# Top-64 attention, MLP, then full attention, with projections and residuals

A Trainium2 kernel in raw Bass, and a series of changes to it. Each change is traced through the code, then its result is given.

The kernel runs a projection, a top-64 attention, an output projection with residual, an MLP, another projection, a full attention and a last projection, one after the other. In `attention_top` each of 8 heads takes 18 pairs of 128-query tiles: the tensor engine forms scores in the five banks of `ps_s`, and the scalar engine copies them into one of four slots of `scores_all`. The vector engine takes the eight largest of each of 64 chunks, finds the 64th largest per row, and `hand_on` passes on the threshold and the maximum, with a branch for doubtful rows. `penalty` on the scalar engine, a subtraction on gpsimd and `exponentials` turn each tile into masked probabilities in `probs[0]` or `probs[1]`; the tensor engine transposes these through `ps_t` and weighs the values into `ps_o`, a bank that also holds the added quadrants and a flag column. Semaphores that count tiles, pairs and transposed groups order the engines.

## The inputs

The reference program's inputs, by name, type and shape:

~~~text
x: float32 [2, 256, 48, 48]
L0_conv_Wq: float32 [256, 256]
L0_conv_bq: float32 [256]
L0_conv_Wk: float32 [256, 256]
L0_conv_bk: float32 [256]
L0_conv_Wv: float32 [256, 256]
L0_conv_bv: float32 [256]
L0_conv_Wo: float32 [256, 256]
L0_conv_bo: float32 [256]
L0_conv_W1: float32 [1024, 256]
L0_conv_b1: float32 [1024]
L0_conv_g1: float32 [1024]
L0_conv_be1: float32 [1024]
L0_conv_W2: float32 [256, 1024]
L0_conv_b2: float32 [256]
L0_conv_g2: float32 [256]
L0_conv_be2: float32 [256]
L1_conv_g: float32 [1, 256, 1, 1]
L1_conv_w_qkv: float32 [768, 256]
L1_conv_w_out: float32 [256, 256]
L1_conv_b_out: float32 [256]
~~~

## The kernel

This version passes the check below. Parts that the changes do not touch are left out, as marked.

~~~python
from contextlib import ExitStack
import numpy as np
import concourse.bass as bass
from concourse import mybir
F32 = mybir.dt.float32
F32R = mybir.dt.float32r
I32 = mybir.dt.int32
ALU = mybir.AluOpType
ACT = mybir.ActivationFunctionType
AX = mybir.AxisListType
P = 128
B, C, N = 2, 256, 48 * 48
KC = C // P
HEADS, D = 8, 32
MLP = 1024
MT = MLP // P
TOPK = 64
BN_EPS = 1e-5
SCALE = float(D) ** -0.5
BANK = 512
PAIR = 2 * P
PAIRS = N // PAIR
MCH = N // P
ALL_PAIRS = B * HEADS * PAIRS
CHUNK = 36
CHUNKS = N // CHUNK
KEEP = 3
REST = 8
ROUNDS = TOPK // 8
LOWEST = -3.0e38
STEEP = 2.0 ** 60
SCOLS = [(c, min(BANK, N - c)) for c in range(0, N, BANK)]
TGROUPS = [(m, min(4, MCH - m)) for m in range(0, MCH, 4)]
NTG = len(TGROUPS)
def cols(start, n):
    return slice(start, start + n) if isinstance(start, int) else bass.ds(start, n)
class Tally:
    semaphore = None
def wait_alone(engine, semaphore, value):
    engine.wait_ge(semaphore, value)
    engine.sem_inc(Tally.semaphore, 1)
def constants(nc, ctx):
    sb = lambda name, shape, dt=F32: ctx.enter_context(nc.sbuf_tensor(name, shape, dt))
# ... lines 44 to 48 left out
    made = ctx.enter_context(nc.semaphore("constants_made"))
    Tally.semaphore = ctx.enter_context(nc.semaphore("waits_alone"))
    with nc.Block() as block:
        @block.gpsimd
        def _(pool):
            pool.memset(k["ident"][:, :], 0.0).then_inc(made, 1)
            pool.wait_ge(made, 1)
            pool.affine_select(out=k["ident"][:, :], in_=k["ident"][:, :], compare_op=ALU.not_equal,
                               fill=1.0, base=0, pattern=[[-1, P]],
                               channel_multiplier=1).then_inc(made, 1)
        @block.vector
        def _(dve):
            dve.memset(k["ones"][:, :], 1.0)
            dve.wait_ge(made, 2)
            for quadrant in range(4):
                rows = slice(D * quadrant, D * quadrant + D)
                dve.tensor_copy(k["add_up"][rows, :], k["ident"][rows, rows])
    return k
def project_heads(nc, xs, w_q, w_k, w_v, q_parts, k_parts, v_all, x=None, biases=None):
    CW = BANK
    NCH = B * N // CW
    ctx = ExitStack()
    with ctx:
        layer = "p0_" if biases else "p1_"
        sb = lambda name, shape, dt=F32: ctx.enter_context(nc.sbuf_tensor(layer + name, shape, dt))
        sem = lambda name: ctx.enter_context(nc.semaphore(layer + name))
        SLOTS = 4
# ... lines 76 to 78 left out
        ps = [ctx.enter_context(nc.psum_tensor(f"{layer}ps{n}", [P, BANK], F32)) for n in range(SLOTS)]
        ps_v = [ctx.enter_context(nc.psum_tensor(f"{layer}ps_v{n}", [P, C], F32)) for n in range(2)]
# ... lines 81 to 132 left out
        def _(act):
            if biases:
                act.wait_ge(bias_loaded, 48)
            for n, (c, t, oc) in enumerate(pieces):
                act.wait_ge(qk_done, n + 1)
                if n >= SLOTS:
                    act.wait_ge(stored[n % SLOTS], 32 * (n // SLOTS))
                if biases:
                    act.activation(high[n % SLOTS][:, :], ps[n % SLOTS][:, :], ACT.Identity,
                                   bias=bias[:, t, oc:oc + 1]).then_inc(high_ready, 1)
                else:
                    act.activation(high[n % SLOTS][:, :], ps[n % SLOTS][:, :], ACT.Copy).then_inc(high_ready, 1)
        @block.vector
        def _(dve):
            if biases:
                dve.wait_ge(bias_loaded, 48)
            for n, (c, t, oc) in enumerate(pieces):
                dve.wait_ge(high_ready, n + 1)
                high_n = high[n % SLOTS][:, :].bitcast(F32)
                if biases:
                    dve.scalar_tensor_tensor(rest[n % SLOTS][:, :], ps[n % SLOTS][:, :], bias[:, t, oc:oc + 1], high_n,
                                             ALU.add, ALU.subtract).then_inc(rest_ready, 1)
                else:
                    dve.tensor_tensor(rest[n % SLOTS][:, :], ps[n % SLOTS][:, :], high_n,
                                      ALU.subtract).then_inc(rest_ready, 1)
                dve.wait_ge(v_done, n + 1)
                if biases:
                    dve.tensor_tensor(v_all[:, n, :], ps_v[n % 2][:, :], bias_v[:, :], ALU.add).then_inc(v_kept, 1)
                else:
                    dve.tensor_copy(v_all[:, n, :], ps_v[n % 2][:, :]).then_inc(v_kept, 1)
HEAD_TILES = B * MCH
AHEAD_Q = 3
# ... lines 165 to 173 left out
def attention_top(nc, cst, q_parts, k_parts, v_all, o_all):
    ctx = ExitStack()
    with ctx:
        sb = lambda name, shape, dt=F32: ctx.enter_context(nc.sbuf_tensor("a_" + name, shape, dt))
        sem = lambda name: ctx.enter_context(nc.semaphore("a_" + name))
# ... lines 179 to 193 left out
        sums = sb("sums", [P, 2])
        one_by_sum = [sb(f"one_by_sum{n}", [P, 2]) for n in range(2)]
        parts = sb("parts", [P, PAIR])
        ps_s = ctx.enter_context(nc.psum_tensor("a_ps_s", [P, 5 * BANK], F32))
        ps_t = [ctx.enter_context(nc.psum_tensor(f"a_ps_t{n}", [P, BANK], F32)) for n in range(2)]
        ps_o = ctx.enter_context(nc.psum_tensor("a_ps_o", [P, BANK], F32))
        O_COL, FLAG_COL = PAIR, PAIR + 2 * D
        k_loaded, v_ready = [sem(f"k_loaded{b}") for b in range(B)], sem("v_ready")
        q_loaded = [sem(f"q_loaded{n}") for n in range(AHEAD_Q)]
        buffers_set = sem("buffers_set")
        scores_done, scores_kept = sem("scores_done"), sem("scores_kept")
        tops_taken, dve_order = sem("tops_taken"), sem("dve_order")
        beyond_ready, beyond_counted, any_ready = sem("beyond_ready"), sem("beyond_counted"), sem("any_ready")
        kth_ready = sem("kth_ready")
        penalty_ready, masked_ready, probs_ready = sem("penalty_ready"), sem("masked_ready"), sem("probs_ready")
        turned, turned_kept = sem("turned"), sem("turned_kept")
        weighed, parts_ready, added, o_kept = sem("weighed"), sem("parts_ready"), sem("added"), sem("o_kept")
        inverse_ready = sem("inverse_ready")
        HEAD_PAIRS = B * PAIRS
        block = ctx.enter_context(nc.Block())
        @block.sync
        def _(sync):
            for b in range(B):
                load_key_parts(sync, k_stack, k_parts, 0, b, k_loaded[b])
                if b == 0:
                    for pair in range(AHEAD_Q):
                        load_query_parts(sync, q_ring, q_parts, 0, pair, q_loaded)
            def per_head(h, h_next):
                for pair in range(HEAD_PAIRS):
                    sync.wait_ge(scores_done, h * HEAD_TILES + 2 * pair + 2)
                    then = pair + AHEAD_Q
                    load_query_parts(sync, q_ring, q_parts, h if then < HEAD_PAIRS else h_next,
                                     then % HEAD_PAIRS, q_loaded)
                    if pair % PAIRS == PAIRS - 1:
                        b = pair // PAIRS
                        load_key_parts(sync, k_stack, k_parts, h_next, b, k_loaded[b])
            with sync.Fori(0, HEADS - 1) as h:
                per_head(h, h + 1)
            per_head(HEADS - 1, HEADS - 1)
            for n in range(AHEAD_Q):
                sync.wait_ge(q_loaded[n], 32 * (HEADS * HEAD_PAIRS // AHEAD_Q + 1))
            for b in range(B):
                sync.wait_ge(k_loaded[b], 64 * (HEADS + 1))
        @block.tensor
        def _(pe):
            pe.sem_inc(parts_ready, 1)
            pe.sem_inc(o_kept, 1)
            def score(s, h, tile, first=False):
                ahead, s = divmod(s, HEAD_TILES)
                b, pair = s // MCH, s // 2
                if s % 2 == 0:
                    pe.wait_ge(q_loaded[pair % AHEAD_Q],
                               (h + ahead) * (32 * HEAD_PAIRS // AHEAD_Q) + 32 * (pair // AHEAD_Q + 1))
                if s % MCH == 0:
                    pe.wait_ge(k_loaded[b], (h + ahead) * 64 + 64)
                if not first:
                    pe.wait_ge(scores_kept, tile)
                for c, n in SCOLS:
                    last = pe.matmul(ps_s[:, c:c + n], q_ring[pair % AHEAD_Q][:, P * (s % 2):P * (s % 2) + P],
                                     k_stack[b][:, c:c + n], start=True, stop=True)
                last.then_inc(scores_done, 1)
            def turn(s, g):
                m0, n = TGROUPS[g]
                for m in range(n):
                    last = pe.transpose(ps_t[(NTG * s + g) % 2][:, P * m:P * m + P],
                                        probs[s % 2][:, P * (m0 + m):P * (m0 + m) + P], cst["ident"][:, :])
                last.then_inc(turned, 1)
            def weigh(s, g, tile):
                pe.wait_ge(turned_kept, tile * NTG + g + 1)
                m0, n = TGROUPS[g]
                for m in range(m0, m0 + n):
                    rows = slice(D * (m % 4), D * (m % 4) + D)
                    last = pe.matmul(ps_o[rows, P * (s % 2):P * (s % 2) + P], v_s[s // MCH][:, m, :], probs_t[:, m, :],
                                     start=m < 4, stop=m + 4 >= MCH)
                if g == NTG - 1:
                    last.then_inc(weighed, 1)
            def count_beyond(pair):
                pe.wait_ge(beyond_ready, pair + 1)
                for u in range(2):
                    last = pe.matmul(ps_o[0:1, FLAG_COL:FLAG_COL + 1], beyond[:, u:u + 1], cst["ones"][:, 0:1],
                                     start=u == 0, stop=u == 1)
                last.then_inc(beyond_counted, 1)
            def add_quadrants(pair):
                pe.wait_ge(parts_ready, pair + 2)
                pe.wait_ge(o_kept, pair + 1)
                for u in range(2):
                    last = pe.matmul(ps_o[:, O_COL + D * u:O_COL + D * u + D], parts[:, P * u:P * u + P],
                                     cst["add_up"][:, :], start=True, stop=True)
                last.then_inc(added, 1)
            score(0, 0, 0, first=True)
            for s in range(1, 5):
                score(s, 0, s)
            count_beyond(0)
            with pe.Fori(0, HEADS) as h:
                for p in range(HEAD_PAIRS):
                    pair, tile, s = h * HEAD_PAIRS + p, h * HEAD_TILES + 2 * p, 2 * p
                    pe.wait_ge(probs_ready, tile + 1)
                    turn(s, 0)
                    turn(s, 1)
                    score(s + 5, h, tile + 5)
                    if p % PAIRS == 0:
                        pe.wait_ge(v_ready, h * B + p // PAIRS + 1)
                    pe.wait_ge(parts_ready, pair + 1)
                    for g in range(NTG):
                        weigh(s, g, tile)
                        if g + 2 < NTG:
                            turn(s, g + 2)
                        if g == 3:
                            score(s + 6, h, tile + 6)
                            pe.wait_ge(probs_ready, tile + 2)
                            turn(s + 1, 0)
                    turn(s + 1, 1)
                    for g in range(NTG):
                        weigh(s + 1, g, tile + 1)
                        if g + 2 < NTG:
                            turn(s + 1, g + 2)
                    add_quadrants(pair)
                    count_beyond(pair + 1)
        @block.scalar
        def _(act):
            def keep_scores(s, tile):
                act.wait_ge(scores_done, tile + 1)
                act.activation(scores_all[:, s % 4, :], ps_s[:, 0:N], ACT.Copy).then_inc(scores_kept, 1)
            def exponentials(s, tile, parity):
                act.wait_ge(masked_ready, tile + 1)
                act.activation(probs[s % 2][:, :], probs[s % 2][:, :], ACT.Exp, scale=SCALE,
                               bias=minus_max[parity][:, s % 2:s % 2 + 1], accum_out=sums[:, s % 2:s % 2 + 1]
                               ).then_inc(probs_ready, 1)
            def keep_turned(s, g, tile):
                m0, n = TGROUPS[g]
                act.wait_ge(turned, tile * NTG + g + 1)
                act.activation(probs_t[:, m0:m0 + n, :],
                               ps_t[(NTG * s + g) % 2][:, 0:n * P].rearrange("p (m q) -> p m q", q=P),
                               ACT.Copy).then_inc(turned_kept, 1)
            def penalty(u, parity):
                act.activation(probs[u][:, :], scores_all[:, 2 * parity + u, :], ACT.Relu, scale=-STEEP,
                               bias=steep_kth[parity][:, u:u + 1]).then_inc(penalty_ready, 1)
            def keep_any(pair):
                act.wait_ge(beyond_counted, pair + 1)
                act.activation(any_missed[:, :].bitcast(F32), ps_o[0:1, FLAG_COL:FLAG_COL + 1],
                               ACT.Copy).then_inc(any_ready, 1)
            for s in range(4):
                keep_scores(s, s)
            keep_any(0)
            act.wait_ge(kth_ready, 1)
            for u in range(2):
                penalty(u, 0)
            with act.Fori(0, HEADS) as h:
                for p in range(HEAD_PAIRS):
                    pair, tile, s, parity = h * HEAD_PAIRS + p, h * HEAD_TILES + 2 * p, 2 * p, p % 2
                    exponentials(s, tile, parity)
                    keep_scores(s + 4, tile + 4)
                    keep_turned(s, 0, tile)
                    keep_turned(s, 1, tile)
                    exponentials(s + 1, tile + 1, parity)
                    keep_turned(s, 2, tile)
                    keep_scores(s + 5, tile + 5)
                    for g in range(3, NTG):
                        keep_turned(s, g, tile)
                    for g in range(NTG):
                        keep_turned(s + 1, g, tile + 1)
                    act.wait_ge(weighed, tile + MCH + 3)
                    act.activation(parts[:, :], ps_o[:, 0:PAIR], ACT.Copy).then_inc(parts_ready, 1)
                    keep_any(pair + 1)
                    act.wait_ge(inverse_ready, pair + 1)
                    act.wait_ge(added, pair + 1)
                    for u in range(2):
                        last = act.activation(o_all[:, s + u, cols(h * D, D)], ps_o[:, O_COL + D * u:O_COL + D * u + D],
                                              ACT.Identity, scale=one_by_sum[parity][:, u:u + 1])
                    last.then_inc(o_kept, 1)
                    act.wait_ge(kth_ready, pair + 2)
                    for u in range(2):
                        penalty(u, 1 - parity)
        @block.gpsimd
        def _(pool):
            pool.sem_inc(weighed, MCH + 1)
            with pool.Fori(0, HEADS) as h:
                for p in range(HEAD_PAIRS):
                    tile = h * HEAD_TILES + 2 * p
                    if p % PAIRS == 0:
                        b = p // PAIRS
                        wait_alone(pool, weighed, h * HEAD_TILES + b * MCH + 1)
                        pool.tensor_copy(v_s[b][:, :, :],
                                         v_all[:, b * MCH:b * MCH + MCH, cols(h * D, D)]).then_inc(v_ready, 1)
                    for u in range(2):
                        pool.wait_ge(penalty_ready, tile + u + 1)
                        pool.tensor_tensor(probs[u][:, :], scores_all[:, 2 * (p % 2) + u, :], probs[u][:, :],
                                           ALU.subtract).then_inc(masked_ready, 1)
        @block.vector
        def _(dve):
            at = {"n": 0}
            def counted(instruction):
                at["n"] += 1
                instruction.then_inc(dve_order, 1)
                return at["n"]
            after = lambda n: dve.wait_ge(dve_order, n)
            def chunk_tops(tile, s, between=lambda c: None):
                wait_alone(dve, scores_kept, tile + 1)
                for c in range(CHUNKS):
                    last = dve.max(top8[:, s % 2, c, :], scores_all[:, s % 4, CHUNK * c:CHUNK * c + CHUNK])
                    if c < CHUNKS - 1:
                        between(c)
                last.then_inc(tops_taken, 1)
# ... lines 397 to 425 left out
            def mark_beyond(c):
                if c == 1:
                    after(at["n"])
                    counted(dve.tensor_reduce(beyond[:, :], missed[:, :, :], AX.X, ALU.max))
                if c == 3:
                    after(at["n"])
                    dve.tensor_tensor(beyond[:, :], beyond[:, :], best[:, :, TOPK - 1],
                                      ALU.is_gt).then_inc(beyond_ready, 1)
            def hand_on(pair, parity):
                dve.sem_clear(dve_order)
                wait_alone(dve, any_ready, pair + 1)
                doubtful = dve.value_load(any_missed[0:1, 0:1], min_val=0, max_val=0x44000000)
                with dve.If(doubtful > 0):
                    for u in range(2):
                        dve.tensor_scalar(scratch[:, :], scores_all[:, 2 * parity + u, :],
                                          best[:, u, TOPK - 1:TOPK], None, ALU.is_gt, ALU.add,
                                          accum_out=above[:, u:u + 1])
# ... lines 443 to 449 left out
                    with dve.If(again > 0):
                        with dve.Fori(0, 2) as u:
                            dve.tensor_copy(scratch[:, :], scores_all[:, cols(u + 2 * parity, 1), :])
                            with dve.Fori(0, ROUNDS) as r:
                                dve.drain()
                                dve.max(eight[:, :], scratch[:, :])
                                dve.drain()
                                dve.tensor_copy(best[:, cols(u, 1), cols(r * 8, 8)], eight[:, :])
                                dve.match_replace(scratch[:, :], eight[:, :], scratch[:, :], LOWEST)
                            dve.drain()
                    dve.drain()
                dve.tensor_scalar(steep_kth[parity][:, :], best[:, :, TOPK - 1], STEEP, None, ALU.mult)
                dve.tensor_scalar(minus_max[parity][:, :], best[:, :, 0], -SCALE, None,
                                  ALU.mult).then_inc(kth_ready, 1)
            def invert_sums(tile, pair, parity):
                wait_alone(dve, probs_ready, tile + 2)
                dve.reciprocal(one_by_sum[parity][:, :], sums[:, :]).then_inc(inverse_ready, 1)
            dve.memset(flag[:, :], 0.0)
            dve.memset(top8[:, :, CHUNKS:CHUNKS + REST, 1:KEEP], LOWEST).then_inc(buffers_set, 1)
            dve.wait_ge(buffers_set, 1)
            def pair_step(pair, tile, p, first=False, last=False):
                chunk_tops(tile + 1, 2 * p + 1)
                select(pair)
                after(at["n"])
                def between(c):
                    mark_beyond(c)
                    if c == 40 and not first:
                        invert_sums(tile - 2, pair - 1, (p - 1) % 2)
                if last:
                    for c in (1, 3, 40):
                        between(c)
                else:
                    chunk_tops(tile + 2, 2 * p + 2, between)
                hand_on(pair, p % 2)
            chunk_tops(0, 0)
            pair_step(0, 0, 0, first=True)
            with dve.Fori(0, HEADS - 1) as h:
                for p in range(1, HEAD_PAIRS + 1):
                    pair_step(h * HEAD_PAIRS + p, h * HEAD_TILES + 2 * p, p)
            for p in range(1, HEAD_PAIRS):
                pair_step((HEADS - 1) * HEAD_PAIRS + p, (HEADS - 1) * HEAD_TILES + 2 * p, p,
                          last=p == HEAD_PAIRS - 1)
            invert_sums(HEADS * HEAD_TILES - 2, ALL_PAIRS - 1, 1)
            dve.sem_inc(beyond_ready, 1)
            dve.sem_inc(kth_ready, 1)
def project_out(nc, cst, xs, o_all, x, w_o, b_o):
    CW = BANK
    NCH = B * N // CW
    ctx = ExitStack()
    with ctx:
        sb = lambda name, shape, dt=F32: ctx.enter_context(nc.sbuf_tensor("r_" + name, shape, dt))
        sem = lambda name: ctx.enter_context(nc.semaphore("r_" + name))
        w, bias = sb("w", [P, KC, C]), sb("bias", [P, KC])
        a = [sb(f"a{n}", [P, KC, CW]) for n in range(2)]
        ps_t = [ctx.enter_context(nc.psum_tensor(f"r_ps_t{n}", [P, CW], F32)) for n in range(4)]
        ps = [ctx.enter_context(nc.psum_tensor(f"r_ps{n}", [P, CW], F32)) for n in range(4)]
        w_loaded, x_loaded = sem("w_loaded"), [sem(f"x_loaded{b}") for b in range(B)]
        turned, a_ready, proj_done, added = sem("turned"), sem("a_ready"), sem("proj_done"), sem("added")
        xf = xs[:, :, :, :].rearrange("p k b n -> p k (b n)")
        block = ctx.enter_context(nc.Block())
        @block.sync
        def _(sync):
            sync.dma_start(w[:, :, :], w_o.rearrange("(k p) o -> p k o", p=P)).then_inc(w_loaded, 16)
            sync.dma_start(bias[:, :], b_o).then_inc(w_loaded, 16)
            for b in range(B):
                for kc in range(KC):
                    sync.dma_start(xs[:, kc, b, :], x[b, kc * P:kc * P + P, :]).then_inc(x_loaded[b], 16)
        @block.tensor
        def _(pe):
            def turn(c):
                for kc in range(KC):
                    n = KC * c + kc
                    if n >= 4:
                        pe.wait_ge(a_ready, n - 3)
                    for m in range(4):
                        last = pe.transpose(ps_t[n % 4][:, P * m:P * m + P],
                                            o_all[:, 4 * c + m, P * kc:P * kc + P], cst["ident"][:, :])
                    last.then_inc(turned, 1)
            turn(0)
            pe.wait_ge(w_loaded, 32)
            for c in range(NCH):
                if c + 1 < NCH:
                    turn(c + 1)
                pe.wait_ge(a_ready, KC * c + KC)
                for oc in range(KC):
                    n = KC * c + oc
                    if n >= 4:
                        pe.wait_ge(added, n - 3)
                    for kc in range(KC):
                        last = pe.matmul(ps[n % 4][:, :], w[:, kc, P * oc:P * oc + P], a[c % 2][:, kc, :],
                                         start=kc == 0, stop=kc == KC - 1)
                    last.then_inc(proj_done, 1)
        @block.scalar
        def _(act):
            for c in range(NCH):
                if c >= 2:
                    act.wait_ge(proj_done, KC * (c - 1))
                for kc in range(KC):
                    n = KC * c + kc
                    act.wait_ge(turned, n + 1)
                    act.activation(a[c % 2][:, kc, :], ps_t[n % 4][:, :], ACT.Copy).then_inc(a_ready, 1)
        @block.vector
        def _(dve):
            dve.wait_ge(w_loaded, 32)
            dve.wait_ge(x_loaded[0], 16 * KC)
            for c in range(NCH):
                if c * CW + CW > N and c * CW <= N:
                    dve.wait_ge(x_loaded[1], 16 * KC)
                for oc in range(KC):
                    n = KC * c + oc
                    dve.wait_ge(proj_done, n + 1)
                    x_c = xf[:, oc, c * CW:c * CW + CW]
                    dve.scalar_tensor_tensor(x_c, ps[n % 4][:, :], bias[:, oc:oc + 1], x_c,
                                             ALU.add, ALU.add).then_inc(added, 1)
def mlp(nc, cst, xs, x1, w_1, b_1, g_1, be_1, w_2, b_2, g_2, be_2, g_rms):
    CW = BANK
    NCH = B * N // CW
    ctx = ExitStack()
    with ctx:
        sb = lambda name, shape, dt=F32: ctx.enter_context(nc.sbuf_tensor("m_" + name, shape, dt))
        sem = lambda name: ctx.enter_context(nc.semaphore("m_" + name))
# ... lines 571 to 580 left out
        ps_o = ctx.enter_context(nc.psum_tensor("m_ps_o", [P, KC, BANK], F32))
        ps_h = [ctx.enter_context(nc.psum_tensor(f"m_ps_h{n}", [P, BANK], F32)) for n in range(4)]
# ... lines 583 to 594 left out
        def _(sync):
            sync.dma_start(w1_s, w_1.rearrange("(k p) o -> p k o", p=P)).then_inc(w1_loaded, 16)
            for name, src in (("b_1", b_1), ("g_1", g_1), ("be_1", be_1), ("b_2", b_2),
                              ("g_2", g_2), ("be_2", be_2), ("g_rms", g_rms)):
                sync.dma_start(vec[name][:, :], src).then_inc(vec_loaded, 16)
            sync.wait_ge(hid_done, NCH * MT)
            sync.dma_start(w2_s, w_2.rearrange("(k p) o -> p k o", p=P)).then_inc(w2_loaded, 16)
            sync.wait_ge(x1_ready, NCH)
            for kc in range(KC):
                sync.dma_start(x1[kc * P:kc * P + P, :].rearrange("p (c n) -> p c n", n=CW),
                               hid[:, :, kc, :]).then_inc(x1_stored, 16)
            sync.wait_ge(x1_stored, 16 * KC)
        @block.tensor
        def _(pe):
            def hidden(c):
                for mt in range(MT):
                    pe.wait_ge(hid_kept, c * MT + mt + 1)
                    for kc in range(KC):
                        last = pe.matmul(ps_h[mt % 4][:, :], w1_s[:, kc, P * mt:P * mt + P],
                                         xf[:, kc, cols(c * CW, CW)], start=kc == 0, stop=kc == KC - 1)
                    last.then_inc(hid_done, 1)
            pe.wait_ge(w1_loaded, 16)
# ... lines 617 to 619 left out
            with pe.Fori(0, NCH) as c:
                for oc in range(KC):
                    pe.wait_ge(y_kept, c * KC + oc + 1)
                    for mt in range(MT):
                        if oc == 0:
                            pe.wait_ge(relu_done, c * MT + mt + 1)
                        last = pe.matmul(ps_o[:, oc, :], w2_s[:, mt, P * oc:P * oc + P], hid[:, c, mt, :],
                                         start=mt == 0, stop=mt == MT - 1)
                    last.then_inc(y_done, 1)
# ... lines 629 to 678 left out
        def _(dve):
            def hidden_stats(c):
# ... lines 681 to 683 left out
                return last
            def batchnorm(blocks, stats, mean, gamma, beta, scale, shift, var_ready, dev_ready, ready, order):
                for m in range(blocks):
                    last = dve.bn_aggr(mean[:, m, :], stats[:, m, :])
# ... lines 688 to 690 left out
                dve.wait_ge(dev_ready, 1)
                dve.reciprocal(scale[:, :], mean[:, :, 1]).then_inc(bn_order, 1)
                dve.wait_ge(bn_order, order + 2)
                dve.tensor_tensor(scale[:, :], scale[:, :], gamma[:, :], ALU.mult).then_inc(bn_order, 1)
                dve.wait_ge(bn_order, order + 3)
                dve.tensor_tensor(shift[:, :], mean[:, :, 0], scale[:, :], ALU.mult).then_inc(bn_order, 1)
                dve.wait_ge(bn_order, order + 4)
                dve.tensor_tensor(shift[:, :], beta[:, :], shift[:, :], ALU.subtract).then_inc(ready, 1)
# ... lines 699 to 705 left out
            with dve.Fori(0, NCH) as c:
                for oc in range(KC):
                    dve.wait_ge(y_kept, c * KC + oc + 1 + KC)
                    dve.bn_stats(stats2[:, oc, cols(c * 6, 6)], hid[:, c, oc, :]).then_inc(xn_order, 1)
            dve.wait_ge(xn_order, NCH * KC)
            batchnorm(KC, stats2, mean2, vec["g_2"], vec["be_2"], scale2, shift2, var2_ready, dev2_ready,
# ... lines 712 to 731 left out
def attention_full(nc, cst, q_parts, k_parts, v_all, o_all):
    ctx = ExitStack()
    with ctx:
        sb = lambda name, shape, dt=F32: ctx.enter_context(nc.sbuf_tensor("b_" + name, shape, dt))
        sem = lambda name: ctx.enter_context(nc.semaphore("b_" + name))
# ... lines 737 to 745 left out
        ps_s = ctx.enter_context(nc.psum_tensor("b_ps_s", [P, 5 * BANK], F32))
        ps_t = [ctx.enter_context(nc.psum_tensor(f"b_ps_t{n}", [P, BANK], F32)) for n in range(2)]
        ps_o = ctx.enter_context(nc.psum_tensor("b_ps_o", [P, BANK], F32))
# ... lines 749 to 754 left out
        BY_DVE, BY_ACT = 2, NTG - 2
        block = ctx.enter_context(nc.Block())
        @block.sync
        def _(sync):
# ... lines 759 to 763 left out
            def per_head(h, h_next):
                for pair in range(2 * PAIRS):
                    sync.wait_ge(scores_done, h * HEAD_TILES + 2 * pair + 2)
                    then = pair + AHEAD_Q
                    load_query_parts(sync, q_ring, q_parts, h if then < 2 * PAIRS else h_next,
# ... lines 769 to 775 left out
            for n in range(AHEAD_Q):
                sync.wait_ge(q_loaded[n], 32 * (HEADS * 2 * PAIRS // AHEAD_Q + 1))
            for b in range(B):
                sync.wait_ge(k_loaded[b], 64 * (HEADS + 1))
        @block.gpsimd
        def _(pool):
            pool.sem_inc(weighed, MCH + 1)
            with pool.Fori(0, HEADS) as h:
                for b in range(B):
                    wait_alone(pool, weighed, h * HEAD_TILES + b * MCH + 1)
                    pool.tensor_copy(v_s[b][:, :, :],
                                     v_all[:, b * MCH:b * MCH + MCH, cols(h * D, D)]).then_inc(v_ready, 1)
        @block.tensor
        def _(pe):
            pe.sem_inc(kept_by_act, BY_ACT)
            pe.sem_inc(o_ready, 1)
            def score(s, h, tile, first=False):
                ahead, s = divmod(s, HEAD_TILES)
                b, pair = s // MCH, s // 2
                if s % 2 == 0:
                    pe.wait_ge(q_loaded[pair % AHEAD_Q],
                               (h + ahead) * (32 * 2 * PAIRS // AHEAD_Q) + 32 * (pair // AHEAD_Q + 1))
                if s % MCH == 0:
                    pe.wait_ge(k_loaded[b], (h + ahead) * 64 + 64)
                if not first:
                    pe.wait_ge(shifted_ready, tile)
                for c, n in SCOLS:
                    last = pe.matmul(ps_s[:, c:c + n], q_ring[pair % AHEAD_Q][:, P * (s % 2):P * (s % 2) + P],
                                     k_stack[b][:, c:c + n], start=True, stop=True)
                last.then_inc(scores_done, 1)
            def turn(s, g, tile):
                if g < BY_DVE:
                    pe.wait_ge(kept_by_act, tile * BY_ACT + g + BY_ACT - 1)
                elif g < 2 * BY_DVE:
                    pe.wait_ge(kept_by_dve, tile * BY_DVE + g - 1)
                else:
                    pe.wait_ge(kept_by_act, tile * BY_ACT + g - 2 * BY_DVE + 1 + BY_ACT)
                m0, n = TGROUPS[g]
                for m in range(n):
                    last = pe.transpose(ps_t[(NTG * s + g) % 2][:, P * m:P * m + P],
                                        soft[s % 3][:, P * (m0 + m):P * (m0 + m) + P], cst["ident"][:, :])
                last.then_inc(turned, 1)
            def weigh(s, g, tile):
                if g < BY_DVE:
                    pe.wait_ge(kept_by_dve, tile * BY_DVE + g + 1)
                else:
                    pe.wait_ge(kept_by_act, tile * BY_ACT + g - BY_DVE + 1 + BY_ACT)
                m0, n = TGROUPS[g]
                for m in range(m0, m0 + n):
                    rows = slice(D * (m % 4), D * (m % 4) + D)
                    last = pe.matmul(ps_o[rows, 0:P], v_s[s // MCH][:, m, :], soft_t[:, m, :],
                                     start=m < 4, stop=m + 4 >= MCH)
                return last
            def add_quadrants(tile):
                pe.wait_ge(parts_ready, tile + 1)
                pe.matmul(ps_o[:, P:P + D], parts[:, :], cst["add_up"][:, :], start=True, stop=True).then_inc(added, 1)
            score(0, 0, 0, first=True)
            score(1, 0, 1)
            with pe.Fori(0, HEADS) as h:
                for s in range(HEAD_TILES):
# ... lines 836 to 842 left out
                    if s % MCH == 0:
                        pe.wait_ge(v_ready, h * B + s // MCH + 1)
                    pe.wait_ge(o_ready, tile + 1)
                    for g in range(NTG):
# ... lines 847 to 852 left out
        def _(act):
            def exponentials(s, tile):
                act.wait_ge(shifted_ready, tile + 1)
                act.activation(soft[s % 3][:, :], soft[s % 3][:, :], ACT.Exp, scale=-1.0,
                               bias=minus_max[s % 3][:, 0:1], accum_out=sums[s % 2][:, 0:1]).then_inc(soft_ready, 1)
            exponentials(0, 0)
            with act.Fori(0, HEADS) as h:
                for s in range(HEAD_TILES):
                    tile = h * HEAD_TILES + s
                    exponentials(s + 1, tile + 1)
                    for g in range(BY_DVE, NTG):
                        m0, n = TGROUPS[g]
                        act.wait_ge(turned, tile * NTG + g + 1)
                        act.activation(soft_t[:, m0:m0 + n, :],
                                       ps_t[(NTG * s + g) % 2][:, 0:n * P].rearrange("p (m q) -> p m q", q=P),
                                       ACT.Copy).then_inc(kept_by_act, 1)
                    act.wait_ge(weighed, tile + MCH + 2)
                    act.activation(parts[:, :], ps_o[:, 0:P], ACT.Copy).then_inc(parts_ready, 1)
        @block.vector
        def _(dve):
            def shift(s, tile):
                dve.wait_ge(scores_done, tile + 1)
                dve.tensor_scalar(soft[s % 3][:, :], ps_s[:, 0:N], -SCALE, None, ALU.mult, ALU.min,
                                  accum_out=minus_max[s % 3][:, 0:1]).then_inc(shifted_ready, 1)
            def finish(s, h, tile):
                dve.wait_ge(added, tile + 1)
                dve.wait_ge(inverse_ready, tile + 1)
                dve.tensor_scalar(o_all[:, s, cols(h * D, D)], ps_o[:, P:P + D], one_by_sum[s % 2][:, 0:1], None,
                                  ALU.mult).then_inc(o_ready, 1)
            shift(0, 0)
            shift(1, 1)
            with dve.Fori(0, HEADS) as h:
                for s in range(HEAD_TILES):
                    tile = h * HEAD_TILES + s
                    for g in range(BY_DVE):
                        m0, n = TGROUPS[g]
                        dve.wait_ge(turned, tile * NTG + g + 1)
                        dve.tensor_copy(soft_t[:, m0:m0 + n, :],
                                        ps_t[(NTG * s + g) % 2][:, 0:n * P].rearrange("p (m q) -> p m q", q=P)
                                        ).then_inc(kept_by_dve, 1)
                    dve.wait_ge(soft_ready, tile + 1)
                    dve.reciprocal(one_by_sum[s % 2][:, :], sums[s % 2][:, :]).then_inc(inverse_ready, 1)
                    if s:
                        finish(s - 1, h, tile - 1)
                    shift(s + 2, tile + 2)
                finish(HEAD_TILES - 1, h, h * HEAD_TILES + HEAD_TILES - 1)
def output(nc, cst, o_all, x1, w_out, b_out, out):
    CW = BANK
    NCH = B * N // CW
    ctx = ExitStack()
    with ctx:
        sb = lambda name, shape, dt=F32: ctx.enter_context(nc.sbuf_tensor("o_" + name, shape, dt))
        sem = lambda name: ctx.enter_context(nc.semaphore("o_" + name))
        w, bias = sb("w", [P, KC, C]), sb("bias", [P, KC])
        a, y = [sb(f"a{n}", [P, KC, CW]) for n in range(2)], sb("y", [P, KC, B * N])
        ps_t = [ctx.enter_context(nc.psum_tensor(f"o_ps_t{n}", [P, CW], F32)) for n in range(4)]
        ps = [ctx.enter_context(nc.psum_tensor(f"o_ps{n}", [P, CW], F32)) for n in range(4)]
# ... lines 910 to 914 left out
        def _(sync):
            sync.dma_start(w[:, :, :], w_out.rearrange("(k p) o -> p k o", p=P)).then_inc(w_loaded, 16)
            sync.dma_start(bias[:, :], b_out).then_inc(w_loaded, 16)
            for kc in range(KC):
                sync.dma_start(y[:, kc, :], x1[kc * P:kc * P + P, :]).then_inc(x_loaded, 16)
            for c in range(NCH):
                for oc in range(KC):
                    sync.wait_ge(added, KC * c + oc + 1)
                    col = c * CW
                    while col < c * CW + CW:
                        b = col // N
                        n = min(c * CW + CW, b * N + N) - col
                        sync.dma_start(out[b, P * oc:P * oc + P, col - b * N:col - b * N + n],
                                       y[:, oc, col:col + n]).then_inc(stored, 16)
                        col += n
            sync.wait_ge(stored, 16 * KC * (NCH + 1))
        @block.tensor
        def _(pe):
            pe.wait_ge(w_loaded, 32)
            def turn(c):
                for kc in range(KC):
                    n = KC * c + kc
                    if n >= 4:
                        pe.wait_ge(a_ready, n - 3)
                    for m in range(4):
                        last = pe.transpose(ps_t[n % 4][:, P * m:P * m + P],
                                            o_all[:, 4 * c + m, P * kc:P * kc + P], cst["ident"][:, :])
                    last.then_inc(turned, 1)
            turn(0)
            for c in range(NCH):
# ... lines 945 to 947 left out
                for oc in range(KC):
                    n = KC * c + oc
                    if n >= 4:
                        pe.wait_ge(added, n - 3)
                    for kc in range(KC):
                        last = pe.matmul(ps[n % 4][:, :], w[:, kc, P * oc:P * oc + P], a[c % 2][:, kc, :],
# ... lines 954 to 956 left out
        def _(act):
            for c in range(NCH):
                if c >= 2:
                    act.wait_ge(proj_done, KC * (c - 1))
                for kc in range(KC):
                    n = KC * c + kc
                    act.wait_ge(turned, n + 1)
                    act.activation(a[c % 2][:, kc, :], ps_t[n % 4][:, :], ACT.Copy).then_inc(a_ready, 1)
        @block.vector
        def _(dve):
            dve.wait_ge(w_loaded, 32)
            dve.wait_ge(x_loaded, 16 * KC)
            for c in range(NCH):
                for oc in range(KC):
                    n = KC * c + oc
                    dve.wait_ge(proj_done, n + 1)
                    y_c = y[:, oc, c * CW:c * CW + CW]
                    dve.scalar_tensor_tensor(y_c, ps[n % 4][:, :], bias[:, oc:oc + 1], y_c,
                                             ALU.add, ALU.add).then_inc(added, 1)
def build(nc, t, out):
    x1 = nc.dram_tensor("x1", [C, B * N], F32).ap()
    q_parts = nc.dram_tensor("q_parts", [2, C, B * N], F32).ap()
    k_parts = nc.dram_tensor("k_parts", [2, C, B * N], F32).ap()
    ctx = ExitStack()
    with ctx:
        cst = constants(nc, ctx)
        xs = ctx.enter_context(nc.sbuf_tensor("xs", [P, KC, B, N], F32))
        v_top = xs[:, :, :, :].rearrange("p k b n -> p (k b n)").rearrange("p (m c) -> p m c", c=C)
        with nc.sbuf_tensor("x_in", [P, KC, B, N], F32) as x_in:
            project_heads(nc, x_in, t["w_q0"], t["w_k0"], t["w_v0"], q_parts, k_parts, v_top, t["x"],
                          (t["b_q"], t["b_k"], t["b_v"]))
        with nc.sbuf_tensor("o_top", [P, B * MCH, C], F32) as o_top:
# ... lines 989 to 992 left out
        o_all = ctx.enter_context(nc.sbuf_tensor("o_all", [P, B * MCH, C], F32))
        with nc.sbuf_tensor("v_all", [P, B * MCH, C], F32) as v_all:
# ... lines 995 to 997 left out
def per_partition(v, rows=P):
    return np.ascontiguousarray(v.reshape(-1, rows).T)
def kernel(**inputs):
# ... lines 1001 to 1021 left out
    t = {name: nc.dram_tensor(name, v.shape, F32, kind="ExternalInput").ap() for name, v in arrays.items()}
    out = nc.dram_tensor("out", [B, C, N], F32, kind="ExternalOutput").ap()
# ... lines 1024 to 1027 left out
~~~

## The check

Each version is built for the chip and then run in the instruction-level simulator with its race detector on. The run must end, and the outputs must be finite and agree with the reference within bounds. A version can fail by a data race (a PSUM bank conflict among them), a semaphore race, a deadlock, NaN or inf, wrong values, a read of memory that it has not written, or a refusal by the build. The simulator fills memory that was never written with NaN and refuses most reads of bytes that still belong to an earlier tile.

## Change 1, to the kernel above

~~~diff
--- before.py
+++ after.py
@@ -286,29 +286,24 @@
             count_beyond(0)
             with pe.Fori(0, HEADS) as h:
                 for p in range(HEAD_PAIRS):
-                    pair, tile, s = h * HEAD_PAIRS + p, h * HEAD_TILES + 2 * p, 2 * p
-                    pe.wait_ge(probs_ready, tile + 1)
-                    turn(s, 0)
-                    turn(s, 1)
-                    score(s + 5, h, tile + 5)
-                    if p % PAIRS == 0:
-                        pe.wait_ge(v_ready, h * B + p // PAIRS + 1)
-                    pe.wait_ge(parts_ready, pair + 1)
-                    for g in range(NTG):
-                        weigh(s, g, tile)
-                        if g + 2 < NTG:
-                            turn(s, g + 2)
-                        if g == 3:
-                            score(s + 6, h, tile + 6)
-                            pe.wait_ge(probs_ready, tile + 2)
-                            turn(s + 1, 0)
-                    turn(s + 1, 1)
-                    for g in range(NTG):
-                        weigh(s + 1, g, tile + 1)
-                        if g + 2 < NTG:
-                            turn(s + 1, g + 2)
+                    pair, tile = h * HEAD_PAIRS + p, h * HEAD_TILES + 2 * p
+                    for u in range(2):
+                        s = 2 * p + u
+                        pe.wait_ge(probs_ready, tile + u + 1)
+                        turn(s, 0)
+                        turn(s, 1)
+                        score(s + 5, h, tile + u + 5)
+                        if u == 0:
+                            if p % PAIRS == 0:
+                                pe.wait_ge(v_ready, h * B + p // PAIRS + 1)
+                            pe.wait_ge(parts_ready, pair + 1)
+                        for g in range(NTG):
+                            weigh(s, g, tile + u)
+                            if g + 2 < NTG:
+                                turn(s, g + 2)
+                        if u == 0:
+                            count_beyond(pair + 1)
                     add_quadrants(pair)
-                    count_beyond(pair + 1)
         @block.scalar
         def _(act):
             def keep_scores(s, tile):
@@ -332,6 +327,13 @@
                 act.wait_ge(beyond_counted, pair + 1)
                 act.activation(any_missed[:, :].bitcast(F32), ps_o[0:1, FLAG_COL:FLAG_COL + 1],
                                ACT.Copy).then_inc(any_ready, 1)
+            def finish(s, h, pair, parity):
+                act.wait_ge(inverse_ready, pair + 1)
+                act.wait_ge(added, pair + 1)
+                for u in range(2):
+                    last = act.activation(o_all[:, s + u, cols(h * D, D)], ps_o[:, O_COL + D * u:O_COL + D * u + D],
+                                          ACT.Identity, scale=one_by_sum[parity][:, u:u + 1])
+                last.then_inc(o_kept, 1)
             for s in range(4):
                 keep_scores(s, s)
             keep_any(0)
@@ -343,27 +345,19 @@
                     pair, tile, s, parity = h * HEAD_PAIRS + p, h * HEAD_TILES + 2 * p, 2 * p, p % 2
                     exponentials(s, tile, parity)
                     keep_scores(s + 4, tile + 4)
-                    keep_turned(s, 0, tile)
-                    keep_turned(s, 1, tile)
+                    for g in range(NTG):
+                        keep_turned(s, g, tile)
+                    keep_any(pair + 1)
                     exponentials(s + 1, tile + 1, parity)
-                    keep_turned(s, 2, tile)
                     keep_scores(s + 5, tile + 5)
-                    for g in range(3, NTG):
-                        keep_turned(s, g, tile)
+                    act.wait_ge(kth_ready, pair + 2)
+                    penalty(0, 1 - parity)
                     for g in range(NTG):
                         keep_turned(s + 1, g, tile + 1)
                     act.wait_ge(weighed, tile + MCH + 3)
                     act.activation(parts[:, :], ps_o[:, 0:PAIR], ACT.Copy).then_inc(parts_ready, 1)
-                    keep_any(pair + 1)
-                    act.wait_ge(inverse_ready, pair + 1)
-                    act.wait_ge(added, pair + 1)
-                    for u in range(2):
-                        last = act.activation(o_all[:, s + u, cols(h * D, D)], ps_o[:, O_COL + D * u:O_COL + D * u + D],
-                                              ACT.Identity, scale=one_by_sum[parity][:, u:u + 1])
-                    last.then_inc(o_kept, 1)
-                    act.wait_ge(kth_ready, pair + 2)
-                    for u in range(2):
-                        penalty(u, 1 - parity)
+                    penalty(1, 1 - parity)
+                    finish(s, h, pair, parity)
         @block.gpsimd
         def _(pool):
             pool.sem_inc(weighed, MCH + 1)
@@ -473,10 +467,10 @@
                 after(at["n"])
                 def between(c):
                     mark_beyond(c)
-                    if c == 40 and not first:
+                    if c == 60 and not first:
                         invert_sums(tile - 2, pair - 1, (p - 1) % 2)
                 if last:
-                    for c in (1, 3, 40):
+                    for c in (1, 3, 60):
                         between(c)
                 else:
                     chunk_tops(tile + 2, 2 * p + 2, between)
@@ -489,9 +483,9 @@
             for p in range(1, HEAD_PAIRS):
                 pair_step((HEADS - 1) * HEAD_PAIRS + p, (HEADS - 1) * HEAD_TILES + 2 * p, p,
                           last=p == HEAD_PAIRS - 1)
-            invert_sums(HEADS * HEAD_TILES - 2, ALL_PAIRS - 1, 1)
             dve.sem_inc(beyond_ready, 1)
             dve.sem_inc(kth_ready, 1)
+            invert_sums(HEADS * HEAD_TILES - 2, ALL_PAIRS - 1, 1)
 def project_out(nc, cst, xs, o_all, x, w_o, b_o):
     CW = BANK
     NCH = B * N // CW
~~~

The tensor engine's loop becomes per-tile with `count_beyond` between tiles, the scalar engine runs `keep_any` and the penalties earlier and `finish` last, and `invert_sums` moves later. Two things are to be checked: whether each wait on `kth_ready` is met only after `hand_on` has written that pair's `steep_kth`, and whether `keep_any` reads `ps_o` with no tensor-engine write to that bank in flight.

`hand_on` writes `steep_kth[parity]`, then `minus_max[parity]`, whose `.then_inc(kth_ready, 1)` adds one per pair, 144 in all. The scalar loop's trip `pair` waits for `pair + 2`. Up to trip 141 the next increment needs `any_ready` from `keep_any` of the following trip, so the wait has passed by then. Trip 142 awaits 144, from pair 143. That `hand_on` waits for `keep_any(143)`, which stands above the wait, and behind it come `dve.sem_inc(beyond_ready, 1)` and `dve.sem_inc(kth_ready, 1)`, with `invert_sums` now below both. By the Trainium skill's page "PSUM — Partial Sum Buffer", a sequencer's semaphore operation does not wait for dispatched instructions to complete. The last increment can turn 143 into 144 while `steep_kth[1]` is still being written, and `penalty(0, 1 - parity)` reads it too soon.

`keep_any(pair + 1)` follows the last matmul of `count_beyond`. The next write to `ps_o`, in `weigh`, awaits `probs_ready` at `tile + 2`, raised by the second `exponentials` behind `keep_any` in the scalar engine's FIFO, so that place holds.

Verdict: it fails with a semaphore race.

Result: the version failed with a semaphore race.

~~~text
SemaphoreRace: Activation (I-4912) waits for semaphore $129 a_kth_ready >= 144, which can be met by DVE (I-15993) (incremented it to 144) and also by DVE (I-15995) (incremented it to 145): on hardware the wait may pass after either.
~~~

## Change 2, to the kernel above

This one passes the check and is taken as given; some later changes start from it.

~~~diff
--- before.py
+++ after.py
@@ -332,6 +332,13 @@
                 act.wait_ge(beyond_counted, pair + 1)
                 act.activation(any_missed[:, :].bitcast(F32), ps_o[0:1, FLAG_COL:FLAG_COL + 1],
                                ACT.Copy).then_inc(any_ready, 1)
+            def finish(s, h, pair, parity):
+                act.wait_ge(inverse_ready, pair + 1)
+                act.wait_ge(added, pair + 1)
+                for u in range(2):
+                    last = act.activation(o_all[:, s + u, cols(h * D, D)], ps_o[:, O_COL + D * u:O_COL + D * u + D],
+                                          ACT.Identity, scale=one_by_sum[parity][:, u:u + 1])
+                last.then_inc(o_kept, 1)
             for s in range(4):
                 keep_scores(s, s)
             keep_any(0)
~~~

## Change 3, on top of change 2

~~~diff
--- before.py
+++ after.py
@@ -286,29 +286,24 @@
             count_beyond(0)
             with pe.Fori(0, HEADS) as h:
                 for p in range(HEAD_PAIRS):
-                    pair, tile, s = h * HEAD_PAIRS + p, h * HEAD_TILES + 2 * p, 2 * p
-                    pe.wait_ge(probs_ready, tile + 1)
-                    turn(s, 0)
-                    turn(s, 1)
-                    score(s + 5, h, tile + 5)
-                    if p % PAIRS == 0:
-                        pe.wait_ge(v_ready, h * B + p // PAIRS + 1)
-                    pe.wait_ge(parts_ready, pair + 1)
-                    for g in range(NTG):
-                        weigh(s, g, tile)
-                        if g + 2 < NTG:
-                            turn(s, g + 2)
-                        if g == 3:
-                            score(s + 6, h, tile + 6)
-                            pe.wait_ge(probs_ready, tile + 2)
-                            turn(s + 1, 0)
-                    turn(s + 1, 1)
-                    for g in range(NTG):
-                        weigh(s + 1, g, tile + 1)
-                        if g + 2 < NTG:
-                            turn(s + 1, g + 2)
+                    pair, tile = h * HEAD_PAIRS + p, h * HEAD_TILES + 2 * p
+                    for u in range(2):
+                        s = 2 * p + u
+                        pe.wait_ge(probs_ready, tile + u + 1)
+                        turn(s, 0)
+                        turn(s, 1)
+                        score(s + 5, h, tile + u + 5)
+                        if u == 0:
+                            if p % PAIRS == 0:
+                                pe.wait_ge(v_ready, h * B + p // PAIRS + 1)
+                            pe.wait_ge(parts_ready, pair + 1)
+                        for g in range(NTG):
+                            weigh(s, g, tile + u)
+                            if g + 2 < NTG:
+                                turn(s, g + 2)
+                        if u == 0:
+                            count_beyond(pair + 1)
                     add_quadrants(pair)
-                    count_beyond(pair + 1)
         @block.scalar
         def _(act):
             def keep_scores(s, tile):
@@ -350,13 +345,13 @@
                     pair, tile, s, parity = h * HEAD_PAIRS + p, h * HEAD_TILES + 2 * p, 2 * p, p % 2
                     exponentials(s, tile, parity)
                     keep_scores(s + 4, tile + 4)
-                    keep_turned(s, 0, tile)
-                    keep_turned(s, 1, tile)
+                    for g in range(NTG):
+                        keep_turned(s, g, tile)
+                    keep_any(pair + 1)
                     exponentials(s + 1, tile + 1, parity)
-                    keep_turned(s, 2, tile)
                     keep_scores(s + 5, tile + 5)
-                    for g in range(3, NTG):
-                        keep_turned(s, g, tile)
+                    act.wait_ge(kth_ready, pair + 2)
+                    penalty(0, 1 - parity)
                     for g in range(NTG):
                         keep_turned(s + 1, g, tile + 1)
                     act.wait_ge(weighed, tile + MCH + 3)
@@ -480,10 +475,10 @@
                 after(at["n"])
                 def between(c):
                     mark_beyond(c)
-                    if c == 40 and not first:
+                    if c == 60 and not first:
                         invert_sums(tile - 2, pair - 1, (p - 1) % 2)
                 if last:
-                    for c in (1, 3, 40):
+                    for c in (1, 3, 60):
                         between(c)
                 else:
                     chunk_tops(tile + 2, 2 * p + 2, between)
@@ -496,9 +491,10 @@
             for p in range(1, HEAD_PAIRS):
                 pair_step((HEADS - 1) * HEAD_PAIRS + p, (HEADS - 1) * HEAD_TILES + 2 * p, p,
                           last=p == HEAD_PAIRS - 1)
+            dve.sem_inc(beyond_ready, 1)
+            dve.wait_ge(penalty_ready, 2 * ALL_PAIRS)
+            dve.sem_inc(kth_ready, 1)
             invert_sums(HEADS * HEAD_TILES - 2, ALL_PAIRS - 1, 1)
-            dve.sem_inc(beyond_ready, 1)
-            dve.sem_inc(kth_ready, 1)
 def project_out(nc, cst, xs, o_all, x, w_o, b_o):
     CW = BANK
     NCH = B * N // CW
~~~

`count_beyond` moves between a pair's tiles, `keep_any`, a `kth_ready` wait and `penalty(0, 1 - parity)` join the scalar loop's middle above an unchanged tail, and `invert_sums` and the closing increments move. Two things are to be checked: whether `any_ready` and `penalty_ready` advance per pair by what `hand_on` and the gpsimd loop count on, and whether `probs[0]` is rewritten only after its readers finish.

A scalar trip now runs `keep_any(pair + 1)` twice, so `any_ready` grows by two where `hand_on` counts one. It runs three `penalty` calls, where the gpsimd loop counts two through `tile + u + 1`. Both counts run ahead.

The middle `penalty(0, 1 - parity)` follows five `keep_turned(s, g, tile)`, so the transposes of `probs[0]` are done. The tail writes `probs[0]` again while gpsimd, released by the first, may be subtracting into it. These faults act later: the tail's penalties and the next trip stand behind `act.wait_ge(added, pair + 1)`.

Above that line stands the tail's `keep_any(pair + 1)`, which reads column 320 of `ps_o` in partition 0. Its `beyond_counted` value was reached mid-pair. `add_quadrants(pair)` waits for `parts_ready`, raised by the copy just above, and for `o_kept` at `pair + 1`, raised before this trip, then writes columns 256 to 319 on 128 partitions. Nothing orders that write against the read, and two engines in one bank and quadrant collide even on disjoint columns.

Verdict: it fails with a data race.

Result: the version failed with a data race.

~~~text
PsumBankConflict: PSUM bank conflict (core 0): PE WRITE(a_ps_o) and the earlier Activation READ(a_ps_o) both use PSUM bank 7, partitions 0-31, and nothing orders them: the earlier instruction is Activation instruction #61 and engine PE is only synchronized with Activation instructions through #60. Two engines may not access one 2048-byte PSUM bank within the same 32-partition quadrant at the same time, reads included and whether or not their bytes overlap (here partitions 0-0 on Activation and 0-127 on PE): the bank is one single-ported RAM per partition and the hardware does not arbitrate. On trn2 the NEFF runs to completion and NRT reports TRAINIUM_NC_ERROR_TYPE_PSUM_COLLISION (NRT_EXEC_COMPLETED_WITH_ERR, code 1004), a colliding read can return corrupted data and a colliding Activation or DVE write is mostly dropped; measured for every pairing of a PE write, an Activation read or write and a DVE read or write in one block, clean across quadrants and across banks. Order the two with a semaphore wait, or put them on different banks. (neuron-cc's scheduler fences such pairs, in a pass concourse does not run; Tile serializes the accesses to each PSUM bank.)
[cut]
~~~

## Change 4, on top of change 2

~~~diff
--- before.py
+++ after.py
@@ -286,29 +286,24 @@
             count_beyond(0)
             with pe.Fori(0, HEADS) as h:
                 for p in range(HEAD_PAIRS):
-                    pair, tile, s = h * HEAD_PAIRS + p, h * HEAD_TILES + 2 * p, 2 * p
-                    pe.wait_ge(probs_ready, tile + 1)
-                    turn(s, 0)
-                    turn(s, 1)
-                    score(s + 5, h, tile + 5)
-                    if p % PAIRS == 0:
-                        pe.wait_ge(v_ready, h * B + p // PAIRS + 1)
-                    pe.wait_ge(parts_ready, pair + 1)
-                    for g in range(NTG):
-                        weigh(s, g, tile)
-                        if g + 2 < NTG:
-                            turn(s, g + 2)
-                        if g == 3:
-                            score(s + 6, h, tile + 6)
-                            pe.wait_ge(probs_ready, tile + 2)
-                            turn(s + 1, 0)
-                    turn(s + 1, 1)
-                    for g in range(NTG):
-                        weigh(s + 1, g, tile + 1)
-                        if g + 2 < NTG:
-                            turn(s + 1, g + 2)
+                    pair, tile = h * HEAD_PAIRS + p, h * HEAD_TILES + 2 * p
+                    for u in range(2):
+                        s = 2 * p + u
+                        pe.wait_ge(probs_ready, tile + u + 1)
+                        turn(s, 0)
+                        turn(s, 1)
+                        score(s + 5, h, tile + u + 5)
+                        if u == 0:
+                            if p % PAIRS == 0:
+                                pe.wait_ge(v_ready, h * B + p // PAIRS + 1)
+                            pe.wait_ge(parts_ready, pair + 1)
+                        for g in range(NTG):
+                            weigh(s, g, tile + u)
+                            if g + 2 < NTG:
+                                turn(s, g + 2)
+                        if u == 0:
+                            count_beyond(pair + 1)
                     add_quadrants(pair)
-                    count_beyond(pair + 1)
         @block.scalar
         def _(act):
             def keep_scores(s, tile):
~~~

The tensor engine's loop becomes a per-tile loop that issues `count_beyond(pair + 1)` between the pair's two tiles, before `add_quadrants`, while the other engines keep their order. Two things are to be checked: whether `keep_any` reads `ps_o` ordered against the matmuls of `add_quadrants` in that bank, and whether `beyond_ready` can reach `count_beyond`'s value at mid-pair, the last pair included.

`keep_any(pair + 1)` stands below the copy into `parts` and reads column 320 of `ps_o` in partition 0. It waits for `beyond_counted` at `pair + 2`, which `count_beyond(pair + 1)` now raises between the two tiles. `add_quadrants(pair)` comes after the second tile and waits for `parts_ready` at `pair + 2`, raised by that copy, and for `o_kept` at `pair + 1`, raised before this trip. So its matmuls may write columns 256 to 319 of 128 partitions while `keep_any` reads. `ps_o` is one 2 KiB bank and quadrant 0 is common to both; the Trainium skill's page "PSUM — Partial Sum Buffer" states that such accesses collide even on disjoint columns.

`beyond_ready` at `pair + 2` comes from `mark_beyond` at chunk 3, which needs only `keep_scores(s + 4, tile + 4)` from this trip. For the last pair `dve.sem_inc(beyond_ready, 1)` makes 145 once `invert_sums` sees `probs_ready` at 288, which the second `exponentials` raises without `count_beyond`. That place holds; the bank is contested from the first pair.

Verdict: it fails with a data race.

Result: the version failed with a data race.

~~~text
PsumBankConflict: PSUM bank conflict (core 0): PE WRITE(a_ps_o) and the earlier Activation READ(a_ps_o) both use PSUM bank 7, partitions 0-31, and nothing orders them: the earlier instruction is Activation instruction #59 and engine PE is only synchronized with Activation instructions through #58. Two engines may not access one 2048-byte PSUM bank within the same 32-partition quadrant at the same time, reads included and whether or not their bytes overlap (here partitions 0-0 on Activation and 0-127 on PE): the bank is one single-ported RAM per partition and the hardware does not arbitrate. On trn2 the NEFF runs to completion and NRT reports TRAINIUM_NC_ERROR_TYPE_PSUM_COLLISION (NRT_EXEC_COMPLETED_WITH_ERR, code 1004), a colliding read can return corrupted data and a colliding Activation or DVE write is mostly dropped; measured for every pairing of a PE write, an Activation read or write and a DVE read or write in one block, clean across quadrants and across banks. Order the two with a semaphore wait, or put them on different banks. (neuron-cc's scheduler fences such pairs, in a pass concourse does not run; Tile serializes the accesses to each PSUM bank.)
[cut]
~~~

## Change 5, on top of change 2

~~~diff
--- before.py
+++ after.py
@@ -286,29 +286,24 @@
             count_beyond(0)
             with pe.Fori(0, HEADS) as h:
                 for p in range(HEAD_PAIRS):
-                    pair, tile, s = h * HEAD_PAIRS + p, h * HEAD_TILES + 2 * p, 2 * p
-                    pe.wait_ge(probs_ready, tile + 1)
-                    turn(s, 0)
-                    turn(s, 1)
-                    score(s + 5, h, tile + 5)
-                    if p % PAIRS == 0:
-                        pe.wait_ge(v_ready, h * B + p // PAIRS + 1)
-                    pe.wait_ge(parts_ready, pair + 1)
-                    for g in range(NTG):
-                        weigh(s, g, tile)
-                        if g + 2 < NTG:
-                            turn(s, g + 2)
-                        if g == 3:
-                            score(s + 6, h, tile + 6)
-                            pe.wait_ge(probs_ready, tile + 2)
-                            turn(s + 1, 0)
-                    turn(s + 1, 1)
-                    for g in range(NTG):
-                        weigh(s + 1, g, tile + 1)
-                        if g + 2 < NTG:
-                            turn(s + 1, g + 2)
+                    pair, tile = h * HEAD_PAIRS + p, h * HEAD_TILES + 2 * p
+                    for u in range(2):
+                        s = 2 * p + u
+                        pe.wait_ge(probs_ready, tile + u + 1)
+                        turn(s, 0)
+                        turn(s, 1)
+                        score(s + 5, h, tile + u + 5)
+                        if u == 0:
+                            if p % PAIRS == 0:
+                                pe.wait_ge(v_ready, h * B + p // PAIRS + 1)
+                            pe.wait_ge(parts_ready, pair + 1)
+                        for g in range(NTG):
+                            weigh(s, g, tile + u)
+                            if g + 2 < NTG:
+                                turn(s, g + 2)
+                        if u == 0:
+                            count_beyond(pair + 1)
                     add_quadrants(pair)
-                    count_beyond(pair + 1)
         @block.scalar
         def _(act):
             def keep_scores(s, tile):
@@ -350,27 +345,19 @@
                     pair, tile, s, parity = h * HEAD_PAIRS + p, h * HEAD_TILES + 2 * p, 2 * p, p % 2
                     exponentials(s, tile, parity)
                     keep_scores(s + 4, tile + 4)
-                    keep_turned(s, 0, tile)
-                    keep_turned(s, 1, tile)
+                    for g in range(NTG):
+                        keep_turned(s, g, tile)
+                    keep_any(pair + 1)
                     exponentials(s + 1, tile + 1, parity)
-                    keep_turned(s, 2, tile)
                     keep_scores(s + 5, tile + 5)
-                    for g in range(3, NTG):
-                        keep_turned(s, g, tile)
+                    act.wait_ge(kth_ready, pair + 2)
+                    penalty(0, 1 - parity)
                     for g in range(NTG):
                         keep_turned(s + 1, g, tile + 1)
                     act.wait_ge(weighed, tile + MCH + 3)
                     act.activation(parts[:, :], ps_o[:, 0:PAIR], ACT.Copy).then_inc(parts_ready, 1)
-                    keep_any(pair + 1)
-                    act.wait_ge(inverse_ready, pair + 1)
-                    act.wait_ge(added, pair + 1)
-                    for u in range(2):
-                        last = act.activation(o_all[:, s + u, cols(h * D, D)], ps_o[:, O_COL + D * u:O_COL + D * u + D],
-                                              ACT.Identity, scale=one_by_sum[parity][:, u:u + 1])
-                    last.then_inc(o_kept, 1)
-                    act.wait_ge(kth_ready, pair + 2)
-                    for u in range(2):
-                        penalty(u, 1 - parity)
+                    penalty(1, 1 - parity)
+                    finish(s, h, pair, parity)
         @block.gpsimd
         def _(pool):
             pool.sem_inc(weighed, MCH + 1)
@@ -496,9 +483,10 @@
             for p in range(1, HEAD_PAIRS):
                 pair_step((HEADS - 1) * HEAD_PAIRS + p, (HEADS - 1) * HEAD_TILES + 2 * p, p,
                           last=p == HEAD_PAIRS - 1)
+            dve.sem_inc(beyond_ready, 1)
+            dve.wait_ge(penalty_ready, 2 * ALL_PAIRS)
+            dve.sem_inc(kth_ready, 1)
             invert_sums(HEADS * HEAD_TILES - 2, ALL_PAIRS - 1, 1)
-            dve.sem_inc(beyond_ready, 1)
-            dve.sem_inc(kth_ready, 1)
 def project_out(nc, cst, xs, o_all, x, w_o, b_o):
     CW = BANK
     NCH = B * N // CW
~~~

The tensor loop runs per tile with `count_beyond` between tiles, the scalar loop runs `keep_any` and the penalties earlier and `finish` last, and the closing increments precede the last `invert_sums`. Two things are to be checked: whether `penalty_ready` can reach `2 * ALL_PAIRS` without the final `kth_ready` increment, and whether `probs[0]` has been fully read by `turn` before `penalty(0, 1 - parity)` writes it.

`penalty_ready` gains two ahead of the scalar loop and two per trip, so it stands at 2 + 2 * 143 = 288 after trip 142. That trip waits for `kth_ready` at 144, which `hand_on` of pair 143 supplies, and its `count_beyond(143)` needs `beyond_ready` at 144, raised earlier still. `dve.wait_ge(penalty_ready, 2 * ALL_PAIRS)` therefore passes without the last increment, and 145 arrives only after the scalar engine has left its wait for 144. `count_beyond(144)` gets its `beyond_ready` from the line above that wait; `hand_on` of pair 143 has by then awaited `keep_any(143)`, so `count_beyond(143)` has left its own wait for 144.

The five `turn(s, g)` of an even tile read `probs[0]`, each raising `turned` on its last transpose. All five `keep_turned(s, g, tile)`, the last awaiting `tile * NTG + 5`, precede `penalty(0, 1 - parity)`. The Trainium skill's page "TensorE: Matmul & The Clock Gate" states that matmuls complete in program order, so the reads are over. The subtraction by gpsimd ended before `exponentials(s, tile, parity)`. In `ps_o`, `keep_any` precedes the second `exponentials`, whose `probs_ready` the tensor engine awaits before its next `weigh`.

Verdict: it passes the check.

Result: the version passed the check.

## Change 6, on top of change 5

~~~diff
--- before.py
+++ after.py
@@ -467,10 +467,10 @@
                 after(at["n"])
                 def between(c):
                     mark_beyond(c)
-                    if c == 40 and not first:
+                    if c == 60 and not first:
                         invert_sums(tile - 2, pair - 1, (p - 1) % 2)
                 if last:
-                    for c in (1, 3, 40):
+                    for c in (1, 3, 60):
                         between(c)
                 else:
                     chunk_tops(tile + 2, 2 * p + 2, between)
~~~

The vector engine's `invert_sums` for the previous pair moves from chunk 40 to chunk 60 of `chunk_tops`, and the list for the last pair follows. Two things are to be checked: whether `between` is still called with the new chunk index in every pair that needs it, and whether the scalar engine's wait on `inverse_ready` in `finish` can be met without `hand_on` first needing that engine's progress.

`CHUNKS` is 2304 / 36 = 64, and `chunk_tops` calls `between(c)` for c from 0 to 62, so 60 occurs. Pairs 1 to 142 reach it through `chunk_tops(tile + 2, 2 * p + 2, between)`, pair 143 through the list `(1, 3, 60)`, and pair 0 skips it by `first`. That gives 143 inversions, for pairs 0 to 142; the closing `invert_sums` adds the 144th, which `finish` of pair 143 awaits.

`finish` of a pair waits for `inverse_ready` at `pair + 1`, raised during the next `pair_step`, ahead of its `hand_on`. That inversion waits for the second `exponentials` of the scalar trip, which stands behind `keep_any(pair + 1)`. The flag for `keep_any` rests on `beyond_ready`, which `mark_beyond` raises at chunk 3, well before chunk 60, so no circle forms. `hand_on` then finds `any_ready` already raised by that `keep_any`, and both the `kth_ready` wait and `finish` come later in the trip. The closing inversion follows `penalty_ready` at 288, reached in trip 142.

Verdict: it passes the check.

Result: the version passed the check.

## Change 7, on top of change 5

~~~diff
--- before.py
+++ after.py
@@ -345,13 +345,13 @@
                     pair, tile, s, parity = h * HEAD_PAIRS + p, h * HEAD_TILES + 2 * p, 2 * p, p % 2
                     exponentials(s, tile, parity)
                     keep_scores(s + 4, tile + 4)
-                    for g in range(NTG):
+                    keep_turned(s, 0, tile)
+                    keep_turned(s, 1, tile)
+                    exponentials(s + 1, tile + 1, parity)
+                    keep_turned(s, 2, tile)
+                    keep_scores(s + 5, tile + 5)
+                    for g in range(3, NTG):
                         keep_turned(s, g, tile)
-                    keep_any(pair + 1)
-                    exponentials(s + 1, tile + 1, parity)
-                    keep_scores(s + 5, tile + 5)
-                    act.wait_ge(kth_ready, pair + 2)
-                    penalty(0, 1 - parity)
                     for g in range(NTG):
                         keep_turned(s + 1, g, tile + 1)
                     act.wait_ge(weighed, tile + MCH + 3)
@@ -467,10 +467,10 @@
                 after(at["n"])
                 def between(c):
                     mark_beyond(c)
-                    if c == 40 and not first:
+                    if c == 60 and not first:
                         invert_sums(tile - 2, pair - 1, (p - 1) % 2)
                 if last:
-                    for c in (1, 3, 40):
+                    for c in (1, 3, 60):
                         between(c)
                 else:
                     chunk_tops(tile + 2, 2 * p + 2, between)
~~~

The scalar loop's middle returns to interleaving `exponentials(s + 1)` with `keep_turned`, replacing the sequence with `keep_any`, the `kth_ready` wait and `penalty(0, 1 - parity)`, and `invert_sums` moves to chunk 60. Two things are to be checked: whether `any_ready` reaches the value `hand_on` awaits for every pair, and whether `penalty_ready` counts both tiles' penalties, each computed after its `steep_kth` is written.

`keep_any` raises `any_ready`, and the scalar block now calls it once, as `keep_any(0)` ahead of the loop, leaving the count at 1. `hand_on` of pair 0 waits for 1 and writes `steep_kth[0]`. `hand_on` of pair 1 waits for 2 and stays there, so its write of `steep_kth[1]` does not happen.

`penalty_ready` gains two ahead of the loop and then one per trip from `penalty(1, 1 - parity)`, against two that gpsimd counts. The only `kth_ready` wait left is `act.wait_ge(kth_ready, 1)`, also ahead of the loop. Trip 0 reaches its tail: `count_beyond(1)` gets `beyond_ready` from `mark_beyond` at chunk 3, before the stuck `hand_on`, so both tiles are turned and weighed and `parts` is copied. With parity 0 the next line is `penalty(1, 1)`, whose bias is `steep_kth[1][:, 1:2]`, still unwritten.

The starved `any_ready` and the short `penalty_ready` would also stall the engines, but the scalar engine meets this read first, since nothing holds it in trip 0.

Verdict: it reads memory that it has not written, or goes out of bounds.

Result: the version read memory that it had not written, or went out of bounds.

~~~text
RuntimeError: Attempt to read data for sbuf tensor a_steep_kth1 (id: 46) accessed memory that's uninitialized
~~~
